# A change to a kernel

A Trainium2 kernel in Tile. Each change is traced through the code before it is run; then its result is given, and at the end why.

## The inputs

From the reference program:

~~~python
kernel_name = 'mk_adj_resnorm_d2_adj_256_4917a7'
_drawn_inputs = setup_inputs
def setup_inputs(seed: int = 0):
    np.random.seed(seed)
    _w = jnp.asarray
    def _rec_inputs():
        import jax
        import jax.numpy as jnp
        _gk = jax.random.key(seed)
        x = -0.0002928 + 1 * jax.random.normal(jax.random.fold_in(_gk, 1), (8, 2048, 256), jnp.float32)
        _a = jax.random.bernoulli(jax.random.fold_in(_gk, 2), 0.00390625, (2048, 2048))
        _a = jnp.logical_or(_a, jnp.swapaxes(_a, -1, -2))
        _a = jnp.logical_or(_a, jnp.eye(2048, dtype=bool))
        adj = _a.astype(jnp.int32)
        return x, adj
    x, adj = _rec_inputs()
    def _L0_gnn_setup():
        import jax, jax.numpy as jnp
        import numpy as np
        ALPHA = 0.2
        NEG_INF = -1000000000000.0
        key = jax.random.key(seed)
        k1, k2, k3, k4, k5 = jax.random.split(key, 5)
        B, N, C_in, C_out = (8, 2048, 256, 256)
        inp = jax.random.normal(k1, (B, N, C_in), dtype=jnp.float32)
        adj = jax.random.randint(k2, (N, N), 0, 2, dtype=jnp.int32)
        limit = 1.414 * np.sqrt(6.0 / (C_in + C_out))
        W1 = jax.random.uniform(k3, (C_in, C_out), jnp.float32, -limit, limit)
        W2 = jax.random.uniform(k4, (C_in, C_out), jnp.float32, -limit, limit)
        W3 = jax.random.uniform(k5, (C_in, C_out), jnp.float32, -limit, limit)
        return {'inp': inp, 'adj': adj, 'W1': W1, 'W2': W2, 'W3': W3}
    _L0_gnn_all = _L0_gnn_setup()
    _L0_gnn_in = {k: v for k, v in _L0_gnn_all.items() if k in ('W1', 'W2', 'W3', )}
    del _L0_gnn_all
    def _L1_gnn_setup():
        import jax, jax.numpy as jnp
        import numpy as np
        IN_DIM = 256
        OUT_DIM = 64
        NUM_HEADS = 4
        ALPHA = 0.2
        NEG_INF = -9000000000000000.0
        key = jax.random.key(seed)
        k1, k2, k3, k4 = jax.random.split(key, 4)
        B, N = (4, 2048)
        h = jax.random.normal(k1, (B, N, IN_DIM), dtype=jnp.float32)
        adj = jax.random.randint(k2, (N, N), 0, 2, dtype=jnp.int32)
        W = jax.random.normal(k3, (IN_DIM, NUM_HEADS * OUT_DIM), dtype=jnp.float32) * (1.0 / np.sqrt(IN_DIM))
        a = jax.random.normal(k4, (2 * OUT_DIM,), dtype=jnp.float32) * (1.0 / np.sqrt(2 * OUT_DIM))
        return {'h': h, 'adj': adj, 'W': W, 'a': a}
    _L1_gnn_all = _L1_gnn_setup()
    _L1_gnn_in = {k: v for k, v in _L1_gnn_all.items() if k in ('W', 'a', )}
    del _L1_gnn_all
    return {
        "x": x,
        "adj": adj,
        "L0_gnn_W1": _L0_gnn_in["W1"],
        "L0_gnn_W2": _L0_gnn_in["W2"],
        "L0_gnn_W3": _L0_gnn_in["W3"],
        "L1_gnn_W": _L1_gnn_in["W"],
        "L1_gnn_a": _L1_gnn_in["a"],
    }
def setup_inputs(seed=0):
    import zlib
    import numpy as np
    out = dict(_drawn_inputs(seed))
    spreads = {}
    factors = {}
    for name, (base, spread) in spreads.items():
        noise = np.random.default_rng([zlib.crc32(name.encode()), seed]).standard_normal(out[name].shape)
        drawn = base * np.exp(spread * noise) if base else spread * noise
        out[name] = jnp.asarray(drawn.astype(out[name].dtype))
    for name, factor in factors.items():
        out[name] = (out[name] * factor).astype(out[name].dtype)
    return out
~~~

## The kernel

This version passes the check below. Parts that the changes do not touch are left out, as marked.

~~~python
import math
from collections import deque
from contextlib import ExitStack
from functools import partial
from heapq import heappop, heappush
import concourse.bass as bass
import concourse.tile as tile
from concourse import mybir
from concourse.bass import ts
from concourse.masks import make_identity
from concourse._compat import with_exitstack
F32 = mybir.dt.float32
BF16 = mybir.dt.bfloat16
I32 = mybir.dt.int32
I16 = mybir.dt.int16
I8 = mybir.dt.int8
AF = mybir.ActivationFunctionType
ALU = mybir.AluOpType
AX = mybir.AxisListType
PSUM = bass.MemoryType.PSUM
AT = bass.IndirectOffsetOnAxis
P = 128
ALPHA = 0.2
EPS = 1e-5
H = 4
D = 64
MASKED = -127.0
DOWN = 2.0**-60
UP = 2.0**60
LOWEST = -3.0e38
SLOTS = (36, 24, 22, 21, 20, 19, 19, 18, 17, 17, 16, 15, 15, 14, 13, 12)
CHUNK = 2
RING = 16
SPLIT = 16
LEAD = 5
LATE = 6
SLACK = 9
AHEAD = 2
BLOCKS = 24
SHARE = 5
FAR = float(2**16)
class Weights:
    def __init__(self, nc, const, tmp, ps_tile, w1, w2, w3, wq, a, C, tag):
        KC = C // P
        self.ident = const.tile([P, P], F32, tag="ident", name=f"{tag}ident")
        make_identity(nc, self.ident)
        self.mhalf = const.tile([P, 1], F32, tag="mhalf", name=f"{tag}mhalf")
        nc.gpsimd.memset(self.mhalf, -0.5)
        self.roots = const.tile([P, 2], F32, tag="roots", name=f"{tag}roots")
        nc.gpsimd.memset(self.roots[:, 0:1], EPS)
        nc.gpsimd.memset(self.roots[:, 1:2], -math.log(2.0) / 3.0)
        self.w3 = const.tile([P, KC, C], F32, tag="w3", name=f"{tag}w3_sb")
        self.sqs = const.tile([P, KC, C + 3 * H], F32, tag="wqs", name=f"{tag}wqs")
        self.wqs = self.sqs[:, :, H:]
        self.A = const.tile([P, KC, C], F32, tag="A", name=f"{tag}A")
        a_bc = const.tile([P, 2 * D], F32, tag="a_bc", name=f"{tag}a_bc")
        w12 = tmp.tile([P, 2, KC, C], F32, tag="t", name=f"{tag}w12")
        for t, src in ((w12[:, 0], w1), (w12[:, 1], w2), (self.w3, w3)):
            nc.scalar.dma_start(t, src.rearrange("(k p) d -> p k d", p=P))
        nc.scalar.dma_start(self.wqs[:, :, :C], wq.rearrange("(k p) d -> p k d", p=P))
        nc.scalar.dma_start(a_bc, a.rearrange("(o d) -> o d", o=1).to_broadcast([P, 2 * D]))
        self.given = w12, a_bc
        self.of = nc, tmp, ps_tile, C, tag
    def products(self):
        nc, tmp, ps_tile, C, tag = self.of
        w12, a_bc = self.given
        KC = C // P
        wT = tmp.tile([P, 2, KC, C], F32, tag="t", name=f"{tag}wT")
# ... lines 69 to 88 left out
        for k in range(KC):
            for j in range(2):
                prod = tmp.tile([P, H, D], F32, tag="t", name=f"{tag}wa_{k}_{j}")
# ... lines 92 to 101 left out
    def rows_of(self, nc, const, j, C):
        self.wd = const.tile([P, C // P, P], F32, tag="wd", name="wd")
        nc.gpsimd.memset(self.wd, 0.0)
        for k in range(C // P):
            nc.vector.tensor_copy(
                self.wd[:, k, :].rearrange("p (h r) -> p h r", h=H)[:, :, 0],
                self.wqs[:, k, C + (1 - j) * H : C + (2 - j) * H],
            )
@with_exitstack
def fast_path(
    ctx: ExitStack,
    tc: tile.TileContext,
    x: bass.AP,
    adj: bass.AP,
    w1: bass.AP,
    w2: bass.AP,
    w3: bass.AP,
    wq: bass.AP,
    a: bass.AP,
    out: bass.AP,
    flag: bass.AP,
):
    nc = tc.nc
    B, N, C = x.shape
    NT = N // P
    KC = C // P
    HB = B // 2
    HC = HB * C
    MOST = 2 + max(SPLIT - 1, SLOTS[0] // 2)
    HG = HB * H
    HW = HC // 2
    CD = C + H
    QW = 2 * CD
    offs = [sum(SLOTS[:t]) for t in range(NT)]
    total = sum(SLOTS)
    const = ctx.enter_context(tc.tile_pool(name="const", bufs=1))
    ring = ctx.enter_context(tc.tile_pool(name="ring", bufs=RING))
    xop = ctx.enter_context(tc.tile_pool(name="xown", bufs=2))
    xrp = ctx.enter_context(tc.tile_pool(name="xres", bufs=3))
    gp = ctx.enter_context(tc.tile_pool(name="g", bufs=2))
    wp = ctx.enter_context(tc.tile_pool(name="wide", bufs=4))
    qp = ctx.enter_context(tc.tile_pool(name="q", bufs=1))
    hsp = ctx.enter_context(tc.tile_pool(name="hs", bufs=1))
    ep = ctx.enter_context(tc.tile_pool(name="e", bufs=3))
    dp = ctx.enter_context(tc.tile_pool(name="diag", bufs=4))
    sp = ctx.enter_context(tc.tile_pool(name="small", bufs=4))
    ps = ctx.enter_context(tc.tile_pool(name="ps", bufs=4, space=PSUM))
    psa = ctx.enter_context(tc.tile_pool(name="psa", bufs=4, space=PSUM))
    def ps_tile(name):
        return ps.tile([P, 512], F32, tag="ps", name=name)
    def acc_tile(name):
        return psa.tile([P, 512], F32, tag="acc", name=name)
    def ring_tile(name):
        return ring.tile([P, CHUNK * 2 * QW], F32, tag="ring", name=name)
    def wide_tile(name):
        return wp.tile([P, 2 * QW], F32, tag="t", name=name)
    def gather(dst, table, index):
        nc.gpsimd.indirect_dma_start(
            out=dst, out_offset=None, in_=table, in_offset=AT(ap=index, axis=0),
            bounds_check=table.shape[0] - 1, oob_is_err=False,
        )
    def scatter(group, table, index, src):
        nc.gpsimd.engine_nop()
        ins = nc.gpsimd.indirect_dma_start(
            out=table, out_offset=AT(ap=index, axis=0), in_=src, in_offset=None
        )
        tc.declare_no_dep(ins.ins, group=group, reason="no row is written twice")
        tc.add_to_no_dep_group(group, ins.ins)
    xg = [tc.dram_tile([N, HC], F32, name=f"xg_{h}") for h in range(2)]
    edges = tc.dram_tile([N, N], I16, name="edges")
    x1s = [tc.dram_tile([N, HC], F32, name=f"x1s_{h}") for h in range(2)]
    qg = [tc.dram_tile([N, 2 * QW], F32, name=f"qg_{h}") for h in range(2)]
    own_d = [tc.dram_tile([N, HG], F32, name=f"own_{h}") for h in range(2)]
# ... lines 175 to 177 left out
    setup.__enter__()
    w = Weights(nc, const, wp, ps_tile, w1, w2, w3, wq, a, C, "")
    ident = w.ident
    twice = const.tile([P, 64], F32, tag="twice", name="twice")
    nc.vector.tensor_tensor(twice, ident[:, :64], ident[:, 64:], ALU.add)
    adjs = []
    for it in range(NT):
# ... lines 185 to 187 left out
    count = xrp.tile([P, N], I16, tag="xr", name="count")
    nc.gpsimd.iota(count, pattern=[[1, N]], base=1, channel_multiplier=0)
    ids = const.tile([P, NT], F32, tag="ids", name="ids")
# ... lines 191 to 193 left out
    meta = gp.tile([P, NT, 8], F32, tag="g", name="meta")
    nc.gpsimd.memset(meta, 0.0)
    ones = const.tile([P, P], F32, tag="ones", name="ones")
    nc.gpsimd.memset(ones, 1.0)
    deg = const.tile([P, NT], F32, tag="deg", name="deg")
    junk = hsp.tile([P, N], BF16, tag="hs", name="junk")
    def numbered(r):
        v = r.bitcast(I16)[:, :N]
        nc.vector.scalar_tensor_tensor(v, r[:, :N].bitcast(I32), 0.0, count, ALU.is_gt, ALU.mult)
        return v
# ... lines 204 to 211 left out
    key = const.tile([P, NT], F32, tag="key", name="key")
    nc.vector.scalar_tensor_tensor(key, deg, float(N), ids, ALU.mult, ALU.subtract)
    nkey = const.tile([P, NT], F32, tag="nkey", name="nkey")
# ... lines 215 to 227 left out
    rank = const.tile([P, NT], F32, tag="rank", name="rank")
    ranki = const.tile([P, NT], I32, tag="ranki", name="ranki")
    sign = const.tile([P, NT // 2], F32, tag="sign", name="sign")
# ... lines 231 to 250 left out
    w.products()
    metas = wide_tile("metas")[:NT, : P * 8]
    nc.scalar.dma_start(metas, meta_d.rearrange("(t p) n -> t (p n)", p=P))
    ranked = const.tile([P, 2, NT], F32, tag="ranked", name="ranked")
    for i in range(2):
        pm = ps_tile(f"ps_meta_{i}")[:, :NT]
        nc.tensor.transpose(
            pm, metas.rearrange("t (p n) -> t n p", n=8)[:, i, :], ident[:NT, :NT]
        )
        nc.vector.tensor_copy(ranked[:, i, :], pm)
    order = const.tile([P, NT], I32, tag="order", name="order")
    nc.vector.tensor_copy(order, ranked[:, 0, :])
    degs = ranked[:, 1, :]
    orderR = const.tile([P, NT, 2], I32, tag="orderR", name="orderR")
    orderP = const.tile([P, NT, 2], I32, tag="orderP", name="orderP")
    half = const.tile([P, NT, 2], F32, tag="half", name="half")
    oidx = const.tile([P, 2, 2, NT, 2], I32, tag="oidx", name="oidx")
    idx = const.tile([P, total], I32, tag="idx", name="idx")
    neg = const.tile([P, total], F32, tag="neg", name="neg")
    nc.vector.tensor_scalar(
        half.rearrange("p t r -> p (t r)"),
        ids[:, 0:1].to_broadcast([P, 2 * NT]), 63.5, None, ALU.is_gt,
    )
    for r in range(2):
        rr = slice(64 * r, 64 * r + 64)
        pr = ps_tile(f"ps_half_{r}")[:, :NT]
        for c in range(2):
            nc.tensor.matmul(
                pr[64 * c : 64 * c + 64],
                lhsT=ident[rr, rr],
                rhs=ranked[rr, 0, :],
                start=True,
                stop=True,
                tile_position=(64 * r, 64 * c),
            )
        nc.vector.tensor_copy(orderR[:, :, r], pr)
    nc.vector.scalar_tensor_tensor(orderP, orderR, 2.0, half, ALU.mult, ALU.add)
    setup.__exit__(None, None, None)
    ctx.enter_context(tc.manual_schedule(engines={mybir.EngineType.Pool}))
    def checks():
        worst = wide_tile("worst")[:, :P]
        nc.gpsimd.memset(worst, 0.0)
        bad = const.tile([P, NT + 3], F32, tag="bad", name="bad")
        found, known = bad[:, NT + 1 : NT + 2], bad[:, NT + 2 : NT + 3]
        nc.vector.tensor_scalar(bad[:, :NT], degs, 0.5, None, ALU.is_lt)
        listless = wide_tile("listless")[:, :total]
        nc.vector.tensor_scalar(listless, neg, 0.0, 0.0, ALU.is_lt, ALU.add, accum_out=found)
        nc.vector.tensor_reduce(known, degs, AX.X, ALU.add)
        nc.vector.tensor_tensor(known, known, found, ALU.add)
        nc.vector.tensor_scalar(bad[:, NT : NT + 1], known, float(total), None, ALU.not_equal)
        nc.vector.tensor_reduce(worst[:, 0:1], bad[:, : NT + 1], AX.X, ALU.max)
        yield
        pb = ps_tile("ps_bad")
        nc.tensor.transpose(pb[:, :P], worst, ident)
        yield
        most = const.tile([P, 1], F32, tag="most", name="most")
        nc.vector.tensor_reduce(most[0:1, :], pb[0:1, :P], AX.X, ALU.max)
        nc.vector.tensor_copy(flag, most[0:1, :])
        yield
        nc.vector.scalar_tensor_tensor(half, half, 2.0 * N, orderR, ALU.mult, ALU.add)
        for h in range(2):
            for j in range(2):
                nc.vector.tensor_scalar(
                    oidx[:, h, j], half, float((h * HB + j) * N), None, ALU.add
                )
    up = list(range(NT))[::-1]
    def statistics(y, name):
        st = sp.tile([P, 2, nc.vector.BN_STATS_DIM], F32, tag="st", name=f"st_{name}")
        for i in range(2):
            nc.vector.bn_stats(st[:, i, :], y[:, 2 * i : 2 * i + 2, :].rearrange("p b c -> p c b"))
            yield
        mv = st.rearrange("p i (b s) -> p (i b) s", s=3)
        return mv[:, :, 1], mv[:, :, 2]
    def root(mv, name):
        _, var = mv
        z = sp.tile([P, HB], F32, tag="z", name=f"z_{name}", bufs=2)
        nc.scalar.activation(z, var, AF.Ln, bias=w.roots[:, 0:1], scale=1.0 / C)
        nc.scalar.activation(z, z, AF.Exp, bias=w.roots[:, 1:2], scale=-0.5)
        return z
    def factors(mv, z, name):
        mean, var = mv
        rstd = sp.tile([P, HB], F32, tag="rstd", name=f"rstd_{name}")
        nc.vector.scalar_tensor_tensor(rstd, z, 1.0 / C, z, ALU.mult, ALU.mult)
        nc.vector.scalar_tensor_tensor(rstd, var, EPS * C, rstd, ALU.add, ALU.mult)
        nc.vector.scalar_tensor_tensor(
            rstd, rstd, 3.0 * 2.0 ** (-2.0 / 3.0), z, ALU.subtract, ALU.mult, reverse0=True
        )
        nmr = sp.tile([P, HB], F32, tag="nmr", name=f"nmr_{name}")
        nc.vector.scalar_tensor_tensor(nmr, mean, -1.0, rstd, ALU.mult, ALU.mult)
        return rstd, nmr
    def normalise(dst, y, b, rstd, nmr):
        nc.scalar.activation(
            dst[:, b, :], y[:, b, :], AF.Identity,
            bias=nmr[:, b : b + 1], scale=rstd[:, b : b + 1],
        )
    def due(distance, stage, *args):
        heappush(events, (clock[0] + distance, len(stamps), partial(stage, *args)))
        stamps.append(None)
    def turn(src, name, i, dst):
        pt = ps_tile(f"ps_t_{name}_{i}")
        for j in range(4):
            nc.tensor.transpose(pt[:, ts(j, P)], src[:, ts(4 * i + j, P)], ident)
        due(2, nc.scalar.copy, dst[:, ts(i, 512)], pt)
    def project(srcT, weight, name, i, distance, evict):
        pp = ps_tile(f"ps_p_{name}_{i}")
        for j in range(2):
            for k in range(KC):
                nc.tensor.matmul(
                    pp[:, ts(j, C)],
                    lhsT=srcT[:, ts((2 * i + j) * KC + k, P)],
                    rhs=weight[:, k, :],
                    start=(k == 0),
                    stop=(k == KC - 1),
                )
        due(distance, evict, i, pp)
    class Unit:
        def __init__(self, layer, h, t):
            self.layer, self.h, self.t = layer, h, t
            self.K = SLOTS[t]
            self.name = f"{layer}_{h}_{t}"
            n = self.K
            if layer == 0 and n >= SPLIT:
                n = CHUNK * ((n + 2) // (2 * CHUNK))
            elif n > RING * CHUNK * 3 // 4:
                n = -(-n // 2)
            self.parts = [(0, n), (n, self.K - n)][: 1 if n == self.K else 2]
            self.chunks = [[] for _ in self.parts]
            self.p = [None] * len(self.parts)
            self.ps = [None] * len(self.parts)
            self.m, self.s, self.diags = [], [], []
            self.xo = None
            self.ready = False
    scored, tabled = [0], [0]
    late = deque()
    events, stamps = [], []
    clock = [0]
    credits = [RING]
    jobs = deque()
    def chunk_job(u, i, c):
        k0, K = u.parts[i]
        n = min(CHUNK, K - c * CHUNK)
        r = ring_tile(f"s_{u.name}_{i}_{c}")
        table = (xg, qg)[u.layer][u.h]
        rows = r[:, : CHUNK * table.shape[1]].rearrange("p (s w) -> p s w", s=CHUNK)
        for s in range(n):
            o = offs[u.t] + k0 + c * CHUNK + s
            gather(rows[:, s, :], table[:, :], idx[:, o : o + 1])
        u.chunks[i].append((rows, n, clock[0]))
    def pump():
        while jobs and credits[0] > 0 and jobs[0][0]():
            credits[0] -= 1
            jobs.popleft()[1]()
    listed = [False] * NT
    loaded = {}
    def list_job(t):
        r = ring_tile(f"nb_{t}")
        if t in up[:3]:
            gather(r[:, :N].bitcast(I32), adj, order[:, t : t + 1])
        else:
            gather(r.bitcast(I16)[:, :N], edges[:, :], order[:, t : t + 1])
        loaded[t] = r
    def neighbours(t):
        K, o = SLOTS[t], offs[t]
        while t not in loaded:
            yield
        at = clock[0] + 4
        while clock[0] < at:
            yield
        v = loaded[t].bitcast(I16)[:, :N]
# ... lines 420 to 422 left out
        some = sp.tile([P, 8 * BLOCKS], F32, tag="some", name=f"some_{t}", bufs=1)
# ... lines 424 to 429 left out
        m = sp.tile([P, 40], F32, tag="m", name=f"m_{t}", bufs=2)
# ... lines 431 to 436 left out
        far = sp.tile([P, 40], F32, tag="far", name=f"far_{t}", bufs=2)[:, :K]
# ... lines 438 to 440 left out
        )
        listed[t] = True
    def own_rows(u):
        u.xo = xop.tile([P, HC], F32, tag="xo", name=f"xo_{u.name}")
        gather(u.xo, xg[u.h][:, :], order[:, u.t : u.t + 1])
    def before0(u):
        if u.xo is None:
            own_rows(u)
        xo = u.xo
        u.xr = xrp.tile([P, 2, HW], F32, tag="xr", name=f"xr_{u.name}")
        for r in range(2):
            for c in range(2):
                nc.sync.dma_start(
                    u.xr[64 * c : 64 * c + 64, r, :], xo[64 * r : 64 * r + 64, ts(c, HW)]
                )
        for _ in range(4):
            yield
        xT = wide_tile(f"xT_{u.name}")
        for i in range(2):
            turn(xo, f"x_{u.name}", i, xT)
            yield
        for _ in range(3):
            yield
        while scored[0] < u.index - 1:
            yield
        u.g = gp.tile([P, HC], F32, tag="g", name=f"g_{u.name}")
        for i in range(2):
            project(
                xT, w.A, f"g_{u.name}", i, 2,
                lambda i, pp: nc.scalar.copy(u.g[:, ts(i, 512)], pp),
            )
            yield
        yield
        yield
        yield
        u.ready = True
    def logits0(u):
        while not u.ready:
            yield 0
        for i, (k0, K) in enumerate(u.parts):
            n, o = f"{u.name}_{i}", offs[u.t] + k0
            last = i == len(u.parts) - 1
            if i == 0:
                both = ep.tile([P, 2, HB, MOST], F32, tag="e", name=f"e_{n}")
            e = both[:, i, :, : 1 + K + 1]
            for k in range(K):
                c, s = divmod(k, CHUNK)
                while len(u.chunks[i]) <= c:
                    yield 0
                while clock[0] < u.chunks[i][c][2] + 3:
                    yield 0
                rows = u.chunks[i][c][0]
                for b in range(HB):
                    jt = sp.tile([P, C], BF16, tag="j", name=f"j_{n}_{k}_{b}", bufs=4)
                    nc.vector.tensor_tensor_reduce(
                        out=jt,
                        in0=rows[:, s, ts(b, C)],
                        in1=u.g[:, ts(b, C)],
                        scale=1.0,
                        scalar=0.0,
                        op0=ALU.mult,
                        op1=ALU.add,
                        accum_out=e[:, b, 1 + k : 2 + k],
                    )
                yield 1
            p = e[:, :, 1 : 1 + K]
            nc.vector.scalar_tensor_tensor(p, p, ALPHA, p, ALU.mult, ALU.max)
            nc.vector.tensor_tensor(
                p, p, neg[:, o : o + K].unsqueeze(1).to_broadcast([P, HB, K]), ALU.add
            )
            v = p
            if i:
                v = e[:, :, : 1 + K]
                nc.vector.tensor_copy(e[:, :, 0], u.m[0])
            m = sp.tile([P, HG], F32, tag="m1", name=f"m_{n}")[:, :HB]
            u.m.append(m)
            nc.vector.tensor_reduce(m, v, AX.X, ALU.max)
            nc.vector.tensor_tensor(
                v, v, m.unsqueeze(2).to_broadcast([P, HB, v.shape[2]]), ALU.subtract
            )
            due(2, nc.scalar.activation, v, v, AF.Exp)
            due(4, weights0, u, i, K, e, m)
            yield 0
    def weights0(u, i, K, e, m):
        p = v = e[:, :, 1 : 1 + K]
        sm = sp.tile([P, HG], F32, tag="s1", name=f"s_{u.name}_{i}")[:, :HB]
# ... lines 527 to 540 left out
    def spread_shares(u, e):
        fs = sp.tile([P, 2, 2], F32, tag="f0", name=f"f0_{u.name}", bufs=2)
# ... lines 543 to 556 left out
    def shares(u, G):
        f = sp.tile([P, 2, HG], F32, tag="f", name=f"f_{u.name}", bufs=1)[:, :, :G]
        top = sp.tile([P, HG], F32, tag="top", name=f"top_{u.name}", bufs=1)[:, :G]
# ... lines 560 to 568 left out
        fs = sp.tile([P, 2, 2, HG // 2], F32, tag="fs", name=f"fs_{u.name}", bufs=1)
# ... lines 570 to 603 left out
    def diagonals():
        for u in units[: 2 * NT]:
            for i, (k0, K) in enumerate(u.parts):
                while u.p[i] is None:
                    yield 0
                for k in range(K):
                    diag = dp.tile([P, HB, 64], F32, tag="dg", name=f"dg_{u.name}_{i}_{k}")
                    for b in range(HB):
                        nc.scalar.activation(
                            diag[:, b, :], twice, AF.Copy, scale=u.p[i][:, b, k : k + 1]
                        )
                    u.diags.append(diag)
                    yield 1
    def sums0(u):
        u.accs = []
        for i, (k0, K) in enumerate(u.parts):
            acc = None
            for k in range(K):
                while len(u.diags) <= k0 + k:
                    yield 0
                if acc is None:
                    acc = [acc_tile(f"acc_{u.name}_{i}_{r}") for r in range(2)]
                c, s = divmod(k, CHUNK)
# ... lines 627 to 630 left out
                if i == 1 and k == 4:
                    u.hs = hsp.tile([P, HC], F32, tag="hs", name=f"hs_{u.name}")
                    for r in range(2):
                        for j in range(2):
                            nc.scalar.activation(
                                u.hs[:, ts(2 * r + j, C)], u.accs[0][r][:, ts(j, C)], AF.Copy,
                                scale=u.fs[:, r, j : j + 1],
                            )
                yield 1
            u.accs.append(acc)
    def after0(u):
        h, t, n = u.h, u.t, u.name
        def whole():
            if len(u.parts) == 2:
                for r in range(2):
                    v = u.hs[:, ts(r, HW)]
                    nc.vector.tensor_tensor(v, v, u.accs[1][r], ALU.add)
            else:
                u.hs = hsp.tile([P, HC], F32, tag="hs", name=f"hs_{u.name}")
                for r in range(2):
                    nc.scalar.copy(u.hs[:, ts(r, HW)], u.accs[0][r])
        def turn_h(i):
            if i == 0:
                u.hT = wide_tile(f"hT_{n}")
            turn(u.hs, f"h_{n}", i, u.hT)
        def project_h(i):
            if i == 0:
                u.y = wide_tile(f"y0_{n}")[:, :HC]
                u.yb = u.y.rearrange("p (b c) -> p b c", b=HB)
                u.st = sp.tile([P, 2, nc.vector.BN_STATS_DIM], F32, tag="st", name=f"st_{n}")
            project(u.hT, w.w3, f"h_{n}", i, 3, residual)
        def residual(i, pp):
            nc.vector.scalar_tensor_tensor(
                u.y[:, ts(i, 512)], pp, 0.0, u.xr[:, i, :], ALU.max, ALU.add
            )
            nc.vector.bn_stats(
                u.st[:, i, :], u.yb[:, 2 * i : 2 * i + 2, :].rearrange("p b c -> p c b")
            )
            if i == 1:
                mv = u.st.rearrange("p i (b s) -> p (i b) s", s=3)
                u.mv = mv[:, :, 1], mv[:, :, 2]
                due(2, roots)
        def roots():
            u.z = root(u.mv, n)
            due(2, scales)
        def scales():
            u.scales = factors(u.mv, u.z, n)
            due(2, norms, 0)
            due(3, norms, 2)
        def norms(b0):
            for b in (b0, b0 + 1):
                normalise(u.yb, u.yb, b, *u.scales)
            if b0:
                nc.sync.dma_start(x1s[h][ts(t, P), :], u.y)
                due(2, turn_x, 0)
                due(3, turn_x, 1)
        def turn_x(i):
            if i == 0:
                u.x1T = wide_tile(f"x1T_{n}")
            turn(u.y, f"x1_{n}", i, u.x1T)
            due(4, queries, i)
        def queries(r):
            if r == 0:
                u.qrow = qp.tile([P, 2, QW + 2 * H], F32, tag="q", name=f"q_{n}")
            for j in range(2):
                i = 2 * r + j
                pq = ps_tile(f"ps_q_{n}_{i}")
                for k in range(KC):
                    nc.tensor.matmul(
                        pq[:, : C + 2 * H],
                        lhsT=u.x1T[:, ts(i * KC + k, P)],
                        rhs=w.sqs[:, k, j * H : j * H + CD + H],
                        start=(k == 0),
                        stop=(k == KC - 1),
                    )
                due(
                    2, nc.scalar.copy, u.qrow[:, r, ts(j, CD + H)], pq[:, : CD + H]
                )
            if r == 1:
                due(3, own_terms)
        def own_terms():
            for c in range(2):
                for j in range(2):
                    nc.sync.dma_start(
                        own_d[h][ts(t, P), ts(2 * c + j, H)].rearrange("(r p) g -> p r g", r=2),
                        u.qrow[64 * c : 64 * c + 64, :, j * (QW + H) : j * (QW + H) + H],
                    )
            late.append((clock[0] + 4, store))
        def store():
            for r in range(2):
                scatter(
                    f"q{h}",
                    qg[h].rearrange("n (q c) -> (n q) c", q=2),
                    orderP[:, t, r : r + 1],
                    u.qrow[:, r, H : H + QW],
                )
            tabled[0] += 1
        split = len(u.parts) == 2
        at = 4 if split else 2
        due(at, whole)
        for i in range(2):
            due(at + 2 + i, turn_h, i)
            due(at + 7 + i, project_h, i)
    def before1(u):
        h, t = u.h, u.t
        u.own = sp.tile([P, HG], F32, tag="own", name=f"own_{u.name}")
        nc.sync.dma_start(u.own, own_d[h][ts(t, P), :])
        u.ready = True
        yield
    def logits1(u):
        while not u.ready:
            yield 0
        for i, (k0, K) in enumerate(u.parts):
            n, o = f"{u.name}_{i}", offs[u.t] + k0
            wide = [P, K, HG]
            so = u.own.rearrange("p (b g) -> p b g", b=HB)
            e = ep.tile(wide, F32, tag="e", name=f"e_{n}")
            for c in range(-(-K // CHUNK)):
                while len(u.chunks[i]) <= c:
                    yield 0
                while clock[0] < u.chunks[i][c][2] + 5:
                    yield 0
                rows, ns, _ = u.chunks[i][c]
                nc.vector.tensor_tensor(
                    e[:, c * CHUNK : c * CHUNK + ns, :].rearrange("p s (b g) -> p s b g", b=HB),
                    rows[:, :ns, :].rearrange("p s (b w) -> p s b w", b=HB)[:, :, :, C:],
                    so.unsqueeze(1).to_broadcast([P, ns, HB, H]),
                    ALU.add,
                )
# ... lines 760 to 766 left out
            m = sp.tile([P, HG], F32, tag="m1", name=f"m1_{n}")
# ... lines 768 to 771 left out
            yield 0
            pw = ps_tile(f"p_{n}")[:, : K * HG].rearrange("p (k c) -> p k c", k=K)
            sm = sp.tile([P, HG], F32, tag="s1", name=f"s1_{n}")
            nc.vector.tensor_reduce(sm, p.rearrange("p k c -> p c k"), AX.X, ALU.add)
# ... lines 776 to 788 left out
    def sums1(u):
        u.xr = xrp.tile([P, 2, HW], F32, tag="xr", name=f"xr_{u.name}")
# ... lines 791 to 826 left out
    def after1(u):
# ... lines 828 to 857 left out
        yield
        yb = y.rearrange("p (b c) -> p b c", b=HB)
        mv = yield from statistics(yb, n)
        def store(o):
            for r in range(2):
                for j in range(2):
                    scatter(
                        "out",
                        out.rearrange("b n c -> (b n) c"),
                        oidx[:, h, j, t, r : r + 1],
                        o[:, 2 * r + j, :],
                    )
        rstd, nmr = factors(mv, root(mv, n), n)
        o = wide_tile(f"o_{n}")[:, :HC].rearrange("p (b c) -> p b c", b=HB)
        yield
        for b in range(HB):
            normalise(o, yb, b, rstd, nmr)
            if b % 2 == 1:
                yield
        late.append((clock[0] + LATE, lambda: store(o)))
    units = [Unit(0, h, t) for h in range(2) for t in up]
    mixed = up[:8] + up[15:] + up[8:15]
    units += [Unit(1, 0, t) for t in mixed] + [Unit(1, 1, t) for t in mixed[::-1]]
    for j, u in enumerate(units):
        if j == 0:
            for t in up[:3]:
                jobs.append((lambda: True, lambda t=t: list_job(t)))
        elif j + 2 < NT:
            t = up[j + 2]
            jobs.append((lambda: True, lambda t=t: list_job(t)))
        for i, (k0, K) in enumerate(u.parts):
            for c in range(-(-K // CHUNK)):
                jobs.append(
                    (
                        lambda u=u: listed[u.t] and (u.layer == 0 or tabled[0] >= NT * (u.h + 1)),
                        lambda u=u, i=i, c=c: chunk_job(u, i, c),
                    )
                )
    for j, u in enumerate(units):
        u.index = j
    before = (before0, before1)
    logits = (logits0, logits1)
    sums = (sums0, sums1)
    ahead = [0.0]
    def all_logits():
        for u in units:
            yield from logits[u.layer](u)
            scored[0] += 1
    stream = all_logits()
    drawing, drawn = diagonals(), [0]
    queues = [deque() for _ in range(3)]
    starts, ends, lists = queues
    def tick(limit):
        pump()
        while late and late[0][0] <= clock[0]:
            late.popleft()[1]()
        while events and events[0][0] <= clock[0]:
            heappop(events)[2]()
        if drawn[0] < AHEAD:
            drawn[0] += next(drawing, 0)
        for _ in range(2):
            if ahead[0] < limit:
                ahead[0] += next(stream, 0)
        for queue in queues:
            for _ in range(min(len(queue), 2)):
                if queue and next(queue[0], queue) is queue:
                    queue.popleft()
        clock[0] += 1
    ordered = tc.manual_schedule(
        engines={mybir.EngineType.DVE, mybir.EngineType.Activation, mybir.EngineType.PE}
    )
    ordered.__enter__()
    for t in up[:3]:
        lists.append(neighbours(t))
    for u in units[:3]:
        starts.append(before[u.layer](u))
    for j, u in enumerate(units):
        begun = False
        if 0 < j and j + 2 < NT:
            lists.append(neighbours(up[j + 2]))
        if j == NT:
            ends.append(checks())
        if j == 2 * NT:
            ordered.__exit__(None, None, None)
        ends_of = [u.K - k0 - K for k0, K in u.parts]
        follow = [K for _, K in u.parts[1:]] + [units[min(j + 1, len(units) - 1)].parts[0][1]]
        while len(ends) > 1:
            tick(0)
        if 2 <= j < 10:
            b, i = divmod(j - 2, 2)
            n = ts(i, N // 2)
            nc.gpsimd.dma_start(xg[1][n, ts(b, C)], x[HB + b, n])
        if j + 3 < 2 * NT:
            own_rows(units[j + 3])
        left = float(u.K)
        for share in sums[u.layer](u):
            ahead[0] -= share
            drawn[0] -= share if u.layer == 0 else 0
            left -= share
            i = next(i for i, end in enumerate(ends_of) if left > end or end == 0)
            tick(follow[i] + (SLACK if u.layer == 0 else left - ends_of[i] + LEAD))
            if not begun and left <= u.K / 2 and j + 3 < len(units):
                begun = True
                v = units[j + 3]
                starts.append(before[v.layer](v))
        if u.layer == 0:
            after0(u)
        else:
            ends.append(after1(u))
    while any(queues) or late or events:
        tick(0)
@with_exitstack
def general_path(
    ctx: ExitStack,
    tc: tile.TileContext,
    x: bass.AP,
    adj: bass.AP,
    w1: bass.AP,
    w2: bass.AP,
    w3: bass.AP,
    wq: bass.AP,
    a: bass.AP,
    out: bass.AP,
):
    nc = tc.nc
    B, N, C = x.shape
    NT = N // P
    KC = C // P
    NCH = N // 512
    const = ctx.enter_context(tc.tile_pool(name="gconst", bufs=1))
    maskp = ctx.enter_context(tc.tile_pool(name="gmask", bufs=1))
    xp = ctx.enter_context(tc.tile_pool(name="gxrow", bufs=NT))
    widep = ctx.enter_context(tc.tile_pool(name="gwide", bufs=2 * H))
    valp = ctx.enter_context(tc.tile_pool(name="gval", bufs=1))
    tp = ctx.enter_context(tc.tile_pool(name="gt", bufs=4))
    ptp = ctx.enter_context(tc.tile_pool(name="gpT", bufs=2))
    ep = ctx.enter_context(tc.tile_pool(name="gepi", bufs=2))
    sp = ctx.enter_context(tc.tile_pool(name="gsmall", bufs=8))
    ps = ctx.enter_context(tc.tile_pool(name="gps", bufs=3, space=PSUM))
    psa = ctx.enter_context(tc.tile_pool(name="gpsa", bufs=2, space=PSUM))
    def ps_tile(name):
        return ps.tile([P, 1024], F32, tag="ps", name=name)
    def wide_tile(name):
        return widep.tile([P, N], F32, tag="wide", name=name)
# ... lines 1002 to 1004 left out
    ident = w.ident
    mask = maskp.tile([P, NT, N], I8, tag="mask", name="gmask")
    for it in range(NT):
        t = tp.tile([P, N], I32, tag="t", name=f"gadj_{it}")
        nc.scalar.dma_start(t, adj[ts(it, P), :])
        nc.vector.tensor_scalar(mask[:, it, :], t, 0.0, MASKED, ALU.is_le, ALU.mult)
    def batch(b):
        xrows = []
        for it in range(NT):
            t = xp.tile([P, C], F32, tag="x", name=f"gx_{it}")
            nc.sync.dma_start(t, x[b, ts(it, P), :])
            xrows.append(t)
        def transpose_rows(dst, name):
            for g in range(NT // 4):
                pt = ps_tile(f"gps_x_{name}_{g}").rearrange("p (k n) -> p k n", k=KC)
                for j in range(4):
                    for k in range(KC):
                        nc.tensor.transpose(
                            pt[:, k, ts(j, P)], xrows[4 * g + j][:, ts(k, P)], ident
                        )
                nc.vector.tensor_copy(dst[0][:, ts(g, 512)], pt[:, 0, :])
                nc.scalar.copy(dst[1][:, ts(g, 512)], pt[:, 1, :])
        def transpose_p(t, name):
            pT = ptp.tile([P, NT, P], F32, tag="pT", name=f"gpT_{name}")
            for half in range(2):
                pt = ps_tile(f"gps_t_{name}_{half}").rearrange("p (j n) -> p j n", n=P)
                for j in range(8):
                    nc.tensor.transpose(pt[:, j, :], t[:, ts(half * 8 + j, P)], ident)
                nc.scalar.copy(pT[:, ts(half, 8), :], pt)
            return pT
        def masked_max(t, it, name):
            mx = sp.tile([P, 1], F32, tag="mx", name=f"gmx_{name}")
# ... lines 1037 to 1046 left out
            nm = sp.tile([P, 1], F32, tag="nm", name=f"gnm_{name}")
            nc.vector.tensor_scalar_mul(nm, mx, -1.0)
            return nm
        def layernorm(y, dst, name):
            st = sp.tile([P, nc.vector.BN_STATS_DIM], F32, tag="st", name=f"gst_{name}")
            nc.vector.bn_stats(st, y)
            mv = sp.tile([P, nc.vector.BN_AGGR_DIM], F32, tag="mv", name=f"gmv_{name}")
            nc.vector.bn_aggr(mv, st)
            rstd = sp.tile([P, 1], F32, tag="rstd", name=f"grstd_{name}")
            nc.gpsimd.tensor_scalar_add(rstd, mv[:, 1:2], EPS)
            nc.gpsimd.tensor_tensor(rstd, rstd, w.mhalf, ALU.pow)
            nc.vector.tensor_scalar(dst, y, mv[:, 0:1], rstd, ALU.subtract, ALU.mult)
        xT = [wide_tile(f"gxT_{k}") for k in range(KC)]
# ... lines 1060 to 1074 left out
        h3 = valp.tile([P, NT, C], F32, tag="val", name="gh3")
# ... lines 1076 to 1087 left out
        for it in range(NT):
            t = tp.tile([P, N], F32, tag="t", name=f"gt0_{it}")
# ... lines 1090 to 1103 left out
            sm = sp.tile([P, 1], F32, tag="sm0", name=f"gsm0_{it}")
            nc.scalar.activation(t, t, AF.Exp, bias=nm, accum_out=sm)
            pT = transpose_p(t, f"0_{it}")
            acc = psa.tile([P, 512], F32, tag="acc", name=f"gacc0_{it}")[:, :C]
# ... lines 1108 to 1111 left out
            rs = sp.tile([P, 1], F32, tag="rs0", name=f"grs0_{it}")
            nc.vector.reciprocal(rs, sm)
            u = ep.tile([P, C], F32, tag="u", name=f"gu0_{it}")
            nc.scalar.activation(u, acc, AF.Relu, scale=rs)
            y = ep.tile([P, C], F32, tag="y", name=f"gy0_{it}")
            nc.vector.tensor_tensor(y, u, xrows[it], ALU.add)
            layernorm(y, xrows[it], f"0_{it}")
        xT = [wide_tile(f"gx1T_{k}") for k in range(KC)]
        transpose_rows(xT, "1")
        dT = tp.tile([P, N], F32, tag="t", name="gdT")
# ... lines 1122 to 1133 left out
        q = valp.tile([P, NT, C], F32, tag="val", name="gq")
        s = sp.tile([P, NT, H], F32, tag="s", name="gs", bufs=1)
# ... lines 1136 to 1156 left out
        for it in range(NT):
            sm = sp.tile([P, H], F32, tag="sm1", name=f"gsm1_{it}")
            acc = psa.tile([P, 512], F32, tag="acc", name=f"gacc1_{it}")[:, :C]
            for h in range(H):
                t = tp.tile([P, N], F32, tag="t", name=f"gt1_{it}_{h}")
# ... lines 1162 to 1175 left out
            rs = sp.tile([P, H], F32, tag="rs1", name=f"grs1_{it}")
            nc.vector.reciprocal(rs, sm)
            u = ep.tile([P, C], F32, tag="u", name=f"gu1_{it}")
# ... lines 1179 to 1184 left out
            n = ep.tile([P, C], F32, tag="n", name=f"gn_{it}")
            nc.vector.tensor_scalar_min(n, u, 0.0)
            nc.scalar.activation(n, n, AF.Exp)
            y = ep.tile([P, C], F32, tag="y", name=f"gy1_{it}")
# ... lines 1189 to 1206 left out
):
    nc = tc.nc
    flagp = ctx.enter_context(tc.tile_pool(name="flag", bufs=1))
    flag = flagp.tile([1, 1], I32, tag="flag", name="flag")
# ... lines 1211 to 1216 left out
_INS = ["x", "adj", "L0_gnn_W1", "L0_gnn_W2", "L0_gnn_W3", "L1_gnn_W", "L1_gnn_a"]
def kernel(**inputs):
# ... lines 1219 to 1225 left out
    for name in _INS:
        v = _np.ascontiguousarray(inputs[name])
        arrays[f"in_{name}_dram"] = v
        args.append(
            nc.dram_tensor(
# ... lines 1231 to 1234 left out
    args.append(nc.dram_tensor("out_0_dram", shape, F32, kind="ExternalOutput").ap())
# ... lines 1236 to 1240 left out
~~~

## The check

Each version is built for the chip and then run in the instruction-level simulator with its race detector on. The run must end, and the outputs must be finite and agree with the reference within bounds. A version can fail by a data race, a semaphore race, a deadlock, NaN or inf, wrong values, a read of memory that it has not written, or a refusal by the build. The simulator fills memory that was never written with NaN and refuses most reads of bytes that still belong to an earlier tile. Tile gives a tile its slot at its first write; tiles of one tag take their slots in the order in which the code first writes them, while other ready work may be reordered; a deadlock over slots is found when the kernel is built. The race detector takes semaphore waits and drains, with what follows from them, as order. Queue order serves between TensorE's matmuls and transposes, except in the row-tile case below; on another engine it does not order a compute instruction's write after an earlier compute instruction's read, whatever the distance. It also counts as data races, when nothing orders them, two engines on one PSUM bank and 32-partition quadrant, reads included; two matmuls from different row tiles of one tiling mode into one bank and quadrant; and two Pool instructions in which different Q7 cores both read or both write the same 16 partitions, the cores being counted from each operand's start partition. A wait on an engine's compute instruction covers its earlier compute instructions. Most reads of SBUF or PSUM bytes last written under another tensor's name are refused, padding included.

## Change 1, to the kernel above

~~~diff
--- before.py
+++ after.py
@@ -136,8 +136,8 @@
     total = sum(SLOTS)
     const = ctx.enter_context(tc.tile_pool(name="const", bufs=1))
     ring = ctx.enter_context(tc.tile_pool(name="ring", bufs=RING))
-    xop = ctx.enter_context(tc.tile_pool(name="xown", bufs=2))
-    xrp = ctx.enter_context(tc.tile_pool(name="xres", bufs=3))
+    xop = ctx.enter_context(tc.tile_pool(name="xown", bufs=1))
+    xrp = ctx.enter_context(tc.tile_pool(name="xres", bufs=4))
     gp = ctx.enter_context(tc.tile_pool(name="g", bufs=2))
     wp = ctx.enter_context(tc.tile_pool(name="wide", bufs=4))
     qp = ctx.enter_context(tc.tile_pool(name="q", bufs=1))
@@ -289,7 +289,7 @@
     ctx.enter_context(tc.manual_schedule(engines={mybir.EngineType.Pool}))
     def checks():
         worst = wide_tile("worst")[:, :P]
-        nc.gpsimd.memset(worst, 0.0)
+        nc.vector.memset(worst, 0.0)
         bad = const.tile([P, NT + 3], F32, tag="bad", name="bad")
         found, known = bad[:, NT + 1 : NT + 2], bad[:, NT + 2 : NT + 3]
         nc.vector.tensor_scalar(bad[:, :NT], degs, 0.5, None, ALU.is_lt)
@@ -346,23 +346,25 @@
     def due(distance, stage, *args):
         heappush(events, (clock[0] + distance, len(stamps), partial(stage, *args)))
         stamps.append(None)
-    def turn(src, name, i, dst):
-        pt = ps_tile(f"ps_t_{name}_{i}")
-        for j in range(4):
-            nc.tensor.transpose(pt[:, ts(j, P)], src[:, ts(4 * i + j, P)], ident)
-        due(2, nc.scalar.copy, dst[:, ts(i, 512)], pt)
-    def project(srcT, weight, name, i, distance, evict):
-        pp = ps_tile(f"ps_p_{name}_{i}")
-        for j in range(2):
-            for k in range(KC):
-                nc.tensor.matmul(
-                    pp[:, ts(j, C)],
-                    lhsT=srcT[:, ts((2 * i + j) * KC + k, P)],
-                    rhs=weight[:, k, :],
-                    start=(k == 0),
-                    stop=(k == KC - 1),
-                )
-        due(distance, evict, i, pp)
+    def turn(src, name, dst):
+        for i in range(2):
+            pt = ps_tile(f"ps_t_{name}_{i}")
+            for j in range(4):
+                nc.tensor.transpose(pt[:, ts(j, P)], src[:, ts(4 * i + j, P)], ident)
+            due(2, nc.scalar.copy, dst[:, ts(i, 512)], pt)
+    def project(srcT, weight, name, distance, evict):
+        for i in range(2):
+            pp = ps_tile(f"ps_p_{name}_{i}")
+            for j in range(2):
+                for k in range(KC):
+                    nc.tensor.matmul(
+                        pp[:, ts(j, C)],
+                        lhsT=srcT[:, ts((2 * i + j) * KC + k, P)],
+                        rhs=weight[:, k, :],
+                        start=(k == 0),
+                        stop=(k == KC - 1),
+                    )
+            due(distance + i, evict, i, pp)
     class Unit:
         def __init__(self, layer, h, t):
             self.layer, self.h, self.t = layer, h, t
@@ -456,23 +458,17 @@
         for _ in range(4):
             yield
         xT = wide_tile(f"xT_{u.name}")
-        for i in range(2):
-            turn(xo, f"x_{u.name}", i, xT)
-            yield
-        for _ in range(3):
+        turn(xo, f"x_{u.name}", xT)
+        for _ in range(4):
             yield
         while scored[0] < u.index - 1:
             yield
         u.g = gp.tile([P, HC], F32, tag="g", name=f"g_{u.name}")
-        for i in range(2):
-            project(
-                xT, w.A, f"g_{u.name}", i, 2,
-                lambda i, pp: nc.scalar.copy(u.g[:, ts(i, 512)], pp),
-            )
+        project(
+            xT, w.A, f"g_{u.name}", 2, lambda i, pp: nc.scalar.copy(u.g[:, ts(i, 512)], pp)
+        )
+        for _ in range(5):
             yield
-        yield
-        yield
-        yield
         u.ready = True
     def logits0(u):
         while not u.ready:
@@ -649,16 +645,14 @@
                 u.hs = hsp.tile([P, HC], F32, tag="hs", name=f"hs_{u.name}")
                 for r in range(2):
                     nc.scalar.copy(u.hs[:, ts(r, HW)], u.accs[0][r])
-        def turn_h(i):
-            if i == 0:
-                u.hT = wide_tile(f"hT_{n}")
-            turn(u.hs, f"h_{n}", i, u.hT)
-        def project_h(i):
-            if i == 0:
-                u.y = wide_tile(f"y0_{n}")[:, :HC]
-                u.yb = u.y.rearrange("p (b c) -> p b c", b=HB)
-                u.st = sp.tile([P, 2, nc.vector.BN_STATS_DIM], F32, tag="st", name=f"st_{n}")
-            project(u.hT, w.w3, f"h_{n}", i, 3, residual)
+        def turn_h():
+            u.hT = wide_tile(f"hT_{n}")
+            turn(u.hs, f"h_{n}", u.hT)
+        def project_h():
+            u.y = wide_tile(f"y0_{n}")[:, :HC]
+            u.yb = u.y.rearrange("p (b c) -> p b c", b=HB)
+            u.st = sp.tile([P, 2, nc.vector.BN_STATS_DIM], F32, tag="st", name=f"st_{n}")
+            project(u.hT, w.w3, f"h_{n}", 3, residual)
         def residual(i, pp):
             nc.vector.scalar_tensor_tensor(
                 u.y[:, ts(i, 512)], pp, 0.0, u.xr[:, i, :], ALU.max, ALU.add
@@ -682,13 +676,12 @@
                 normalise(u.yb, u.yb, b, *u.scales)
             if b0:
                 nc.sync.dma_start(x1s[h][ts(t, P), :], u.y)
-                due(2, turn_x, 0)
-                due(3, turn_x, 1)
-        def turn_x(i):
-            if i == 0:
-                u.x1T = wide_tile(f"x1T_{n}")
-            turn(u.y, f"x1_{n}", i, u.x1T)
-            due(4, queries, i)
+                due(2, turn_x)
+        def turn_x():
+            u.x1T = wide_tile(f"x1T_{n}")
+            turn(u.y, f"x1_{n}", u.x1T)
+            due(4, queries, 0)
+            due(6, queries, 1)
         def queries(r):
             if r == 0:
                 u.qrow = qp.tile([P, 2, QW + 2 * H], F32, tag="q", name=f"q_{n}")
@@ -715,7 +708,7 @@
                         own_d[h][ts(t, P), ts(2 * c + j, H)].rearrange("(r p) g -> p r g", r=2),
                         u.qrow[64 * c : 64 * c + 64, :, j * (QW + H) : j * (QW + H) + H],
                     )
-            late.append((clock[0] + 4, store))
+            late.append((clock[0] + 1, store))
         def store():
             for r in range(2):
                 scatter(
@@ -728,9 +721,8 @@
         split = len(u.parts) == 2
         at = 4 if split else 2
         due(at, whole)
-        for i in range(2):
-            due(at + 2 + i, turn_h, i)
-            due(at + 7 + i, project_h, i)
+        due(at + 2, turn_h)
+        due(at + 6, project_h)
     def before1(u):
         h, t = u.h, u.t
         u.own = sp.tile([P, HG], F32, tag="own", name=f"own_{u.name}")
@@ -948,7 +940,7 @@
             n = ts(i, N // 2)
             nc.gpsimd.dma_start(xg[1][n, ts(b, C)], x[HB + b, n])
         if j + 3 < 2 * NT:
-            own_rows(units[j + 3])
+            due(2, own_rows, units[j + 3])
         left = float(u.K)
         for share in sums[u.layer](u):
             ahead[0] -= share
~~~

### Trace

1. Hunks in order.
- Pools: `xown` (tag `xo`) goes from 2 slots to 1, and `xres` (tag `xr`) from 3 to 4.
- `checks`: the memset of `worst` (tag `t`, SBUF) moves from Pool to VectorE.
- `turn` and `project`: each now does both halves in one call and takes two `ps` tiles. The copies of `turn` are both due at +2, the evictions of `project` at `distance + i`.
- `before0`: one `turn`, 4 yields, one `project`, 5 yields.
- `turn_h`, `project_h` and `turn_x` are merged; `queries` falls at +4 and +6.
- `store` of `qrow` is due at +1 in place of +4.
- `after0`: `turn_h` at `at + 2`, `project_h` at `at + 6`.
- Main loop: `own_rows(units[j + 3])` is deferred by `due(2, ...)`.
Left out and not assessed: the setup lines, parts of neighbours, weights0, spread_shares, shares, sums0, sums1, after1, logits1.

2. Space. `xo` is [128, 1024] fp32, 4096 B, so one slot fewer frees 4096 B. `xr` is [128, 2, 512] fp32, 4096 B, and `count` under that tag is 2048 × 2 B, also 4096 B. The extra slot costs 4096 B, so the net change is zero.

3. The memset. `worst` is an fp32 SBUF view, legal on VectorE. It is written whole before `tensor_reduce(worst[:, 0:1], ...)` and the transpose, and Tile tracks both through the same tile.

4. Tick mechanics. Each tick runs `late`, then `events`, then the streams, then the queues. With one entry a queue advances once per tick; with two or more its head advances twice. Pool is under `manual_schedule` throughout, and DVE, ACT and PE until j = 32. With one `xo` slot, the gather of unit v+1 needs every reader of `xo_v` finished: four sync DMAs into `u.xr` and eight PE transposes.

5. Startup. `starts` holds before0 of units 0, 1, 2; `up[0]` = 15, so K = 12, then 13, 14. At j = 0 `due(2, own_rows, units[3])` is pushed at clock 0. Pool emission order:
- clock 0: before0(u0) runs `own_rows`, giving `xo_0`; it advances twice a tick.
- clock 2: the event fires before the queues, giving `xo_3`; then before0(u0) emits `turn(xo_0)`.
- before0(u0) has 4 + 4 + 5 = 13 yields and ends at the 14th advance, clock 6.
- clock 7: before0(u1) finds `u.xo is None` and gathers `xo_1`; `xo_2` follows near clock 14.
The write order of the tag is therefore 0, 3, 1, 2.

6. Is that order feasible with one slot? `xo_3` takes the slot once `xo_0` is released, and the readers of `xo_0` need nothing later on Pool. `xo_1` then needs `xo_3` released, so it needs `turn(xo_3)` on PE and the DMAs of before0(u3). before0(u3) is appended by `starts.append(before[v.layer](v))` once `left <= u.K / 2`, long after u1 and u2 went into the deque, and only `queue[0]` advances. So `turn(xo, "x_u1")` is emitted on PE before `turn(xo, "x_u3")`.

7. The cycle. PE, in manual order, reaches the transposes of `xo_1` first; they wait for the gather of `xo_1`. That gather waits for the slot held by `xo_3`. The release of `xo_3` waits for its transposes, which sit behind those of `xo_1` on PE. Even with free PE ordering, Pool stops at the gather of `xo_1` until before0(u3) is done with `xo_3`. Its `xT` tile of tag `t` comes after `xT_u1` and `xT_u2` in write order, but that is the copy, not the transposes, so the PE order is what carries this argument.

8. Does the passing code contradict this reading? There `own_rows(units[3])` runs at j = 0 before any tick, since `while len(ends) > 1` does not tick. The order is 3, 0, 1, 2 with two slots: `xo_3` parks in one slot while 0, 1, 2 rotate through the other. That works provided `xo_4`, emitted at the start of j = 1, finds a slot: `xo_2` is emitted near clock 14, and j = 0 lasts longer than that. sums0(u0) yields 0 until diagonals exist, which needs `u.ready` near clock 7, twelve logit steps, +4 for `weights0`, then 12 diagonal ticks. So before0(u3) reads `xo_3` about when `xo_4` arrives, and two slots suffice. The parked tile explains the second slot; the delay of 2 ticks moves `xo_3` behind `xo_0` but not behind `xo_1` or `xo_2`.

9. Could the event fire late enough? `heappop` fires when `events[0][0] <= clock[0]`, so at clock 2. `xo_1` cannot be emitted before before0(u0) is exhausted, at clock 6 at the earliest. No printed line alters this, and the order depends only on the Python trace, so it is fixed.

10. A second edge through `xr`. before0(u3) is the fourth `xr` tile of the units, and with 4 slots its DMAs could get a slot without waiting for `residual` of u0. That frees the DMA readers of `xo_3`, but not the PE readers. Also `xr_1` is first written by DMAs from `xo_1`, before `xr_3` in code order; tiles of one tag are first written in code order. So the first write of `xr_3`, a read of `xo_3`, follows that of `xr_1`, which needs `xo_1`, which needs `xo_3` released. This closes the cycle independently of how the PE queue is ordered.

11. Read-before-write in trace order. In before0 advancing twice a tick: `turn` at the first advance of clock c, copies due at c + 2, `project` four advances later at c + 2, after the events of that tick; this just holds. If `turn` falls on the second advance, `project` again comes at c + 2. `u.ready` comes five advances after `project` at p: tick p + 2 or p + 3, set in the queue phase, so logits start at p + 3 or later, after the event of the second eviction at p + 3. In after0, `turn_h` copies land at `at + 4`, before `project_h` at `at + 6`. `turn_x` copies at +2 precede `queries` at +4. `store` follows `own_terms`, which is due +3 after copies due +2.

12. PSUM. Each merged call holds two of four `ps` slots for 2 to 4 ticks, so overlap of before0 and after0 could demand a fifth before an eviction is emitted. That is a possible further slot stall, later in the trace. The accumulation groups in `pp` stay sequential per bank as before.

13. Weighing. The `xo` cycle of steps 7 and 10 is certain on every schedule and arises in the first units; a deadlock over slots is found at build, before any simulation. The `ps` pressure is only possible and of the same kind. The forecast is a deadlock reported by the build.

Verdict before the run: it deadlocks (chance of passing: 4 in 100).

### Result

The version deadlocked.

~~~text
DeadlockException: Deadlock detected!
Tile xo_0_0_14_567 (needed by I-570, InstDMACopy from kernel.py::159) is waiting for a slot of tag 'xo' of pool 'xown' (bufs=1); all of that tag's slots are held by xo_0_0_12_455.
If the tiles on a line above must be live at the same time, raise bufs= for their tag or give some of them another tag.
  line 1228, in kernel: with _tile.TileContext(nc) as tc:
~~~

## Trying a fix

Steps 5, 7 and 10 found this fault. The holder `xo_0_0_12_455` is unit 3's parked row; the waiter `xo_0_0_14_567` is unit 1's, in the pool with `bufs=1`. Gathers must follow unit order, each after its predecessor's `turn`, so `before0` should issue the next one.

~~~diff
--- before.py
+++ after.py
@@ -460,4 +460,6 @@
         xT = wide_tile(f"xT_{u.name}")
         turn(xo, f"x_{u.name}", xT)
+        if u.index + 1 < 2 * NT:
+            own_rows(units[u.index + 1])
         for _ in range(4):
             yield
@@ -940,6 +942,4 @@
             n = ts(i, N // 2)
             nc.gpsimd.dma_start(xg[1][n, ts(b, C)], x[HB + b, n])
-        if j + 3 < 2 * NT:
-            due(2, own_rows, units[j + 3])
         left = float(u.K)
         for share in sums[u.layer](u):
~~~

The tag `xo` is now written in the order 0, 1, 2, 3 up to 31, each gather emitted after the four DMAs and eight transposes that read the previous tile, so one slot suffices. Space is unchanged. The gather can still wait for `residual` of four units earlier through `xr`, a few ticks ahead at most. The main risk is a second stall that the first hid: the merged calls take two of four `ps` slots at once. Chance of passing: 73 in 100.

The patched version passed the check.

The run confirms that one `xo` slot builds and runs, though not on a chip. The patch cures the fault and gives up the change's two-tick deferral. The cause's "each after its predecessor's `turn`" is sufficient, not necessary: a gather emitted earlier in unit order can wait for the slot, provided that nothing which the readers of the previous tile need stands behind it on Pool. The forecast's "a few ticks ahead at most" was an estimate, and the run does not prove the `ps` hunks separately.

## Why change 1 failed

The deciding rule, from the check's text, is that tiles of one tag are first written in code order, and with one slot each write waits for the last reader of the tile before it. A tile gathered ahead of its turn therefore holds back units whose own transposes come first in `starts`. Before the change `bufs=2` protected these lines: unit 3 sat in one slot while 0, 1 and 2 used the other.

On a chip. The build stops while the instructions are being ordered, so no program exists and nothing reaches a chip.

The trace in hindsight. Steps 5 and 6 decided it: the write order on one slot. One inference was too narrow: step 7 concludes that only the PE order holds the transposes of `xo_3`, but they are the first writes of `ps` tiles, so the write order of that tag also keeps them behind those of unit 1.

The message does not choose between the PE edge of step 7 and the `xr` edge of step 10. The length of j = 0 in step 8 rested on left-out lines of `weights0` and `sums0`.

The `ps` doubt of step 12 and the tight tick counts of step 11 are eased: the patched version keeps the merged `turn` and `project` and four `ps` slots, and it passed the check.

To carry over. When a change cuts the slots of a tag that is prefetched, list the order of first writes over the start-up units and compare it with the order in which their readers are emitted. A tile written ahead of its turn keeps a slot until its own readers have run; the build deadlocks where those readers must come after units that need that slot and no other is left for them.
